# A change to a kernel

A Trainium2 kernel in raw Bass. Each change is traced through the code before it is run; then its result is given, and at the end why.

## The inputs

From the reference program:

~~~python
kernel_name = 'mk_perceiver_d1_seqx_r8_48fa9b'
~~~

The reference program's inputs, by name, type and shape:

~~~text
x: float32 [1, 128, 256]
ctx_2048: float32 [1, 2048, 256]
mask_BxS2_bk0: bool [1, 2048]
L0_xattn_norm_w: float32 [256]
L0_xattn_wq: float32 [256, 256]
L0_xattn_wk: float32 [256, 256]
L0_xattn_wv: float32 [256, 256]
L0_xattn_wo: float32 [256, 256]
L0_xattn_wg: float32 [256, 256]
L0_attn_Wq: float32 [256, 256]
L0_attn_Wk: float32 [256, 256]
L0_attn_Wv: float32 [256, 256]
L0_attn_Wo: float32 [256, 256]
L0_attn_bo: float32 [256]
L0_attn_lq1: float32 [8]
L0_attn_lq2: float32 [8]
L0_attn_lk1: float32 [8]
L0_attn_lk2: float32 [8]
L0_ffn_gate_weight: float32 [8, 256]
L0_ffn_gate_up_proj: float32 [8, 1024, 256]
L0_ffn_down_proj: float32 [8, 256, 512]
~~~

## The kernel

This version passes the check below. Parts that the changes do not touch are left out, as marked.

~~~python
from contextlib import ExitStack
import numpy as np
import concourse.bass as bass
from concourse import mybir
F32 = mybir.dt.float32
F32R = mybir.dt.float32r
U8 = mybir.dt.uint8
ALU = mybir.AluOpType
ACT = mybir.ActivationFunctionType
AX = mybir.AxisListType
P = 128
T = 128
C = 256
KC = C // P
S = 2048
NH, HD = 16, 16
PAIRS = NH // 2
ROWS = 2 * HD * 3
ONES_ROW, MASK_ROW = ROWS, ROWS + 1
KROWS = ROWS + 2
BANK = 512
KCH = S // BANK
KRING = 5
KB = S // P
HALF = 2 * BANK
NPIECE = NH * S // HALF
CHUNKS = PAIRS * KB // 2
PT = 6
ROUNDS = 13
TAIL = 4 * ROUNDS
LAG = 2
VW = 32
D2 = HD // 2
SUB = 2 * NH
E, I = 8, 512
IC = I // P
POOL_HI = 4
POOL_D = 5
POOL_COLS = (HD // 2 - POOL_D) * 2 * NH
MASKED = -float(2.0 ** 100)
FLOOR = -float(2.0 ** 96)
FMAX = 3.4028234663852886e38
LAM_INIT = 0.8 - 0.6 * float(np.exp(-0.3 * 12))
LN_EPS, RMS_EPS = 1e-5, 1e-6
C_M0, C_M1, C_S0, C_S1, C_KS, C_KB, C_EPS = range(7)
C_ID = 8
C_SEL = C_ID + P
C_TRI = C_SEL + 64
C_ALL = C_TRI + E * E
# ... lines 50 to 65 left out
def perceiver_layer(nc, x, ctxT, mask2, cst, norm_w, wk, wv, wqg, wo, wqkv, wo2, bo, lams, wr, wgu, wdn, out):
    with ExitStack() as ctx:
        def sb(name, shape, dt=F32):
            return ctx.enter_context(nc.sbuf_tensor(name, shape, dt))
        def sem(name):
            return ctx.enter_context(nc.semaphore(name))
        base = (nc.sbuf_base + 63) // 64 * 64
        KIB = 1024
        arena = sb("arena", [P, 160 * KIB // 4 + 16])
        def at(name, shape, kib, dt=F32):
            return nc.alloc_sbuf_tensor_at(name, shape, dt, offset=base + kib * KIB)
# ... lines 77 to 82 left out
        k_lo = at("k_lo", [P, 2, S], 112, F32R)
        probs = [at(f"probs{i}", [P, BANK], kib) for i, kib in enumerate((128, 130, 132, 134, 150, 158))]
        qneg = at("qneg", [KROWS, 2, PAIRS, T], 128, F32R)
        qstack = at("qstack", [P, PAIRS, 2, T], 136, F32R)
# ... lines 87 to 108 left out
        wv_s, wv_hi, wv_lo = sb("wv_s", [P, KC, C]), sb("wv_hi", [P, KC, C], F32R), sb("wv_lo", [P, KC, C], F32R)
        wo_s, wo2_s = sb("wo_s", [P, KC, C]), sb("wo2_s", [P, KC, C])
        bo_s, lam_s, wr_s = sb("bo_s", [P, C]), sb("lam_s", [P, 4, D2]), sb("wr_s", [P, KC, E])
        warm_out = sb("warm_out", [P, 1])
        warm, power = sb("warm", [P, P]), sb("power", [P, 1])
# ... lines 114 to 116 left out
        gate = sb("gate", [P, C])
        part_max, row_max = sb("part_max", [P, NPIECE]), sb("row_max", [P, 2, ONES_ROW + 1])
        acc_s = sb("acc_s", [P, PAIRS, T])
        den, rden = sb("den", [P, NH]), sb("rden", [P, NH])
        wo_hi, wo_lo, wo2_hi, wo2_lo = wk_hi, wk_lo, wv_hi, wv_lo
        o1 = sb("o1", [P, NH, HD])
        o1f = o1[:].rearrange("p h d -> p (h d)")
        oT_hi, oT_lo = sb("oT_hi", [P, KC, T], F32R), sb("oT_lo", [P, KC, T], F32R)
        x1b = sb("x1b", [P, C])
        x1T_hi, x1T_lo = sb("x1T_hi", [P, KC, T], F32R), sb("x1T_lo", [P, KC, T], F32R)
        qd, kd, vd = sb("qd", [P, D2, SUB]), sb("kd", [P, D2 - POOL_D, SUB]), sb("vd", [P, NH, HD])
        xsum, msq, qscale = sb("xsum", [P, 2]), sb("msq", [P, 2]), sb("qscale", [P, 1])
        half_rstd, half_var = sb("half_rstd", [P, 1]), sb("half_var", [P, 1])
        smax, ssum, srec = sb("smax", [P, SUB]), sb("ssum", [P, SUB]), sb("srec", [P, SUB])
        dif, dif1 = sb("dif", [P, NH, NH]), sb("dif1", [P, NH, NH])
        lsum, lexp, nlam = sb("lsum", [P, 2]), sb("lexp", [P, 2]), sb("nlam", [P, 1])
        sq, ssq, rms = sb("sq", [P, NH, HD]), sb("ssq", [P, NH]), sb("rms", [P, NH])
        x2 = sb("x2", [P, C])
        x2T_hi, x2T_lo = x1T_hi, x1T_lo
        x1c = x2c = h2
        lg, rk, rk2 = sb("lg", [P, E]), sb("rk", [P, E, E]), sb("rk2", [P, E, E])
        rank, lmax, lex, wsel, wsum = sb("rank", [P, E]), sb("lmax", [P, 1]), sb("lex", [P, E]), sb("wsel", [P, E]), sb("wsum", [P, 2])
        ps = ctx.enter_context(nc.psum_tensor("ps", [P, 8, BANK], F32))
        ld = {n: sem("loaded_" + n) for n in
              ("x", "cst", "wk", "wv", "wqg", "nw", "mask", "wo", "wqkv", "wo2", "small")}
        ld_ctx = [sem(f"loaded_ctx{i}") for i in range(KCH)]
        ld_first = sem("loaded_ctx0_second_half")
        ld_gu = [sem(f"loaded_gate_up{e}") for e in range(E)]
        ld_dn = [sem(f"loaded_down{e}") for e in range(E)]
        kst_loaded = [sem(f"kstack_loaded{p}") for p in range(PAIRS)]
        out_saved = sem("out_saved")
        vchain, achain, pchain = sem("vector_chain"), sem("scalar_chain"), sem("pool_chain")
        warm_in = sem("warm_in")
        wk_split, wv_split = sem("wk_split"), sem("wv_split")
        ctx_hi_done, ctx_lo_done = sem("ctx_hi_done"), sem("ctx_lo_done")
        kproj, k_hi_done, k_lo_done = sem("k_projected"), sem("k_hi_done"), sem("k_lo_done")
        vproj, v_kept = sem("v_projected"), sem("v_kept")
        v_pads, max_pads = sem("v_pads"), sem("row_max_pads")
        kst_const = sem("kstack_constant_rows")
        var_ready, rstd_ready = sem("variance_ready"), sem("rstd_ready")
        xn_ready, xT_ready, xT_kept = sem("xn_ready"), sem("xT_ready"), sem("xT_kept")
        qg_proj, q_kept, q_rows = sem("query_gate_projected"), sem("q_kept"), sem("q_constant_rows")
        q_tok_kept, q_turned, g_kept = sem("q_of_tokens_kept"), sem("q_turned"), sem("gate_kept")
        piece, piece_max, rowmax = sem("piece_scored"), sem("piece_max"), sem("row_max_ready")
        mx_turned, mx_kept = sem("max_turned"), sem("max_kept")
        scored, expd, weighed = sem("chunk_scored"), sem("chunk_exp"), sem("chunk_weighed")
        acc_kept, z_ready, o_ready = sem("acc_kept"), sem("z_ready"), sem("o_ready")
        oT_ready, oT_kept, wo_done = sem("oT_ready"), sem("oT_kept"), sem("wo_done")
        k_again, sums_open = sem("keys_for_pool_projected"), sem("score_sums_opened")
        qkv_done, q2_kept, v2_kept = sem("qkv_done"), sem("q2_kept"), sem("v2_kept")
        pool_part, pool_dif, pool_pv = sem("score_part_by_pool"), sem("diff_part_by_pool"), sem("pv_part_by_pool")
        srec_ready, qscale_ready = sem("softmax_scale_ready"), sem("query_scale_ready")
        half_rstd_ready = sem("half_rstd_ready")
        w_split = sem("late_weights_split")
        oT_rest, x1T_rest = sem("oT_rest_kept"), sem("x1T_rest_kept")
        lam_in, lam_exp = sem("lambda_in"), sem("lambda_exp")
        dve_part, s_done = sem("score_part"), sem("scores_done")
        shifted_ready, sexp = sem("shifted_ready"), sem("scores_exp")
        dif_ready, pv_part, pv_done = sem("diff_ready"), sem("pv_part"), sem("pv_done")
        root_kept = sem("root_kept")
        sq_done = sem("square_done")
        logit_done, lg_ready, lex_done = sem("logits_done"), sem("logits_ready"), sem("logits_exp")
        gu_done, th_done = sem("gate_up_done"), sem("tanh_done")
        h_done, h_turned, x2T_rest = sem("hidden_done"), sem("hidden_turned"), sem("x2T_rest_kept")
        gu_hi_pool = sem("gate_up_hi_by_pool")
        gu_hi_done, gu_lo_done = sem("gate_up_hi_done"), sem("gate_up_lo_done")
        h_hi_done, h_lo_done = sem("hidden_hi_done"), sem("hidden_lo_done")
        dn_hi_done, dn_lo_done = sem("down_hi_done"), sem("down_lo_done")
        y_done, out_ready = sem("down_done"), sem("out_ready")
        block = ctx.enter_context(nc.Block())
        def acc_place(p):
            return (6, slice(0, T)) if p == PAIRS - 1 else (6 + p // 4, slice((p % 4) * T, (p % 4 + 1) * T))
        def score_bank(g):
            return 4 + g % 2 if g < TAIL else (4, 5, 1, 2)[(g - TAIL) % 4]
        def max_bank(p):
            return 7 if p <= PAIRS // 2 else 6
        def stack(p):
            return kstack[p // 4][:, p % 4, :]
        @block.sync
        def _(sp):
            def load(dst, src, name):
                sp.dma_start(dst, src).then_inc(ld[name], 16)
            def load_context(i):
                sl = slice(i * BANK, (i + 1) * BANK)
                sp.dma_start(ctx_raw[:, :, sl], ctxT[:, :, sl]).then_inc(ld_ctx[i], 16)
# ... lines 202 to 211 left out
            load(wo_s[:], wo, "wo")
            load(wo2_s[:], wo2, "wo2")
            def load_stack(p):
                m, own = p // 4, slice(32 * (p % 4), 32 * (p % 4) + 32)
                for part, tile in enumerate((k_hi, k_hi, k_lo)):
                    sp.dma_start(stack(p)[32 * part:32 * part + 32].bitcast(F32),
                                 tile[own, m, :].bitcast(F32)).then_inc(kst_loaded[p], 16)
            sp.wait_ge(k_hi_done, 2 * KCH - 1)
# ... lines 220 to 223 left out
            load(wqkv_s[:], wqkv, "wqkv")
            for dst, src in ((bo_s, bo), (lam_s, lams), (wr_s, wr)):
                load(dst[:], src, "small")
            load_stack(2)
# ... lines 228 to 233 left out
            def load_gate_up(e):
                sp.dma_start(gu_w[e][:], wgu[e]).then_inc(ld_gu[e], 16)
            def load_down(e):
                sp.dma_start(dn_w[e][:], wdn[e]).then_inc(ld_dn[e], 16)
# ... lines 238 to 250 left out
            for n in range(3):
                sp.wait_ge(gu_done, n + 1)
                load_down(2 * n + 2)
                load_down(2 * n + 3)
            sp.wait_ge(out_ready, 1)
            sp.dma_start(out, x2[:]).then_inc(out_saved, 16)
            sp.wait_ge(out_saved, 16)
        @block.scalar
        def _(act):
# ... lines 260 to 263 left out
            def context_hi(i):
                sl = slice(i * BANK, (i + 1) * BANK)
                act.wait_ge(ld_ctx[i], 16)
                for kc in range(KC):
                    if i == 0 and kc == 1:
                        act.wait_ge(ld_first, 16)
                    nc.scalar.activation(ctx_hi[:, kc, sl], ctx_raw[:, kc, sl], ACT.Copy).then_inc(ctx_hi_done, 1)
            def key_hi(i):
                ch, m = divmod(i, 2)
                act.wait_ge(kproj, i + 1)
                nc.scalar.activation(k_hi[:, m, ch * BANK:(ch + 1) * BANK], ps[:, i % KRING, :],
                                     ACT.Copy).then_inc(k_hi_done, 1)
# ... lines 276 to 287 left out
            def keep_max(p):
                act.wait_ge(mx_turned, p + 1)
                nc.scalar.activation(qstack[ONES_ROW:ONES_ROW + 1, p, :, :],
                                     ps[ONES_ROW:ONES_ROW + 1, max_bank(p), 0:2 * T].rearrange("o (j t) -> o j t", j=2),
                                     ACT.Copy, scale=-1.0).then_inc(mx_kept, 1)
# ... lines 293 to 301 left out
            def keep_heads(half):
                act.wait_ge(oT_ready, half + 1)
                nc.scalar.activation(oT_hi[:, half, :], ps[:, 3, half * T:(half + 1) * T], ACT.Copy).then_inc(oT_kept, 1)
            for g in range(CHUNKS):
                act.wait_ge(scored, g + 1)
# ... lines 307 to 314 left out
            def gate_up_hi(e, parts=range(KC)):
                act.wait_ge(ld_gu[e], 16)
                for kc in parts:
                    nc.scalar.activation(gu_hi[e][:, kc, :], gu_w[e][:, kc, :], ACT.Copy).then_inc(gu_hi_done, 1)
            def down_hi(e):
                act.wait_ge(ld_dn[e], 16)
                if e == 1:
                    act.wait_ge(qkv_done, 3)
                nc.scalar.activation(dn_hi[e][:], dn_w[e][:], ACT.Copy).then_inc(dn_hi_done, 1)
# ... lines 324 to 352 left out
            act.wait_ge(oT_ready, 3)
            nc.scalar.activation(oT_hi[:], ps[:, 1, 0:C].rearrange("p (c t) -> p c t", c=KC), ACT.Copy).then_inc(oT_kept, 1)
            act.wait_ge(achain, 2)
            nc.scalar.activation(warm_out[:], warm[:, 0:1], ACT.Exp).then_inc(achain, 1)
# ... lines 357 to 360 left out
            def tanh(e):
                act.wait_ge(gu_done, e + 1)
                if e >= 2:
                    act.wait_ge(h_turned, e - 1)
                if e == 0:
                    act.wait_ge(half_rstd_ready, 1)
                nc.scalar.activation(th[:, e % 2, :], ps[:, 4 + e % 2, :], ACT.Tanh,
                                     scale=half_rstd[:, 0:1]).then_inc(th_done, 1)
            def hidden_hi(e):
                act.wait_ge(h_turned, e + 1)
                if e >= 2:
                    act.wait_ge(y_done, e - 1)
                nc.scalar.activation(h_hi[:, e % 2, :], ps[:, 2 + e % 2, :], ACT.Copy).then_inc(h_hi_done, 1)
# ... lines 374 to 383 left out
        def _(pool):
            chain = [0]
            def link(ins):
                chain[0] += 1
                ins.then_inc(pchain, 1)
                pool.wait_ge(pchain, chain[0])
            nc.gpsimd.memset(warm[:], 0.0).then_inc(warm_in, 1)
            nc.gpsimd.memset(power[:], -0.5).then_inc(warm_in, 1)
            nc.gpsimd.memset(row_max[:], 0.0).then_inc(max_pads, 1)
            pool.wait_ge(warm_in, 2)
            def root(col, src, scale, eps):
                link(nc.gpsimd.tensor_scalar(rstd[:, col:col + 1], src, scale, eps, ALU.mult, ALU.add))
                nc.gpsimd.tensor_tensor(rstd[:, col:col + 1], rstd[:, col:col + 1], power[:],
                                        ALU.pow).then_inc(rstd_ready, 1)
            def const_rows(p):
                r = slice(ONES_ROW, KROWS)
                nc.gpsimd.tensor_scalar(stack(p)[r], mask_u8[r, :], cs[r, C_KS:C_KS + 1], cs[r, C_KB:C_KB + 1],
                                        ALU.mult, ALU.add).then_inc(kst_const, 1)
                pool.wait_ge(kst_const, p + 1)
            pool.wait_ge(var_ready, 1)
            root(0, mv[:, 0, 1:2], 1.0 + RMS_EPS, LN_EPS * RMS_EPS)
            pool.wait_ge(rstd_ready, 1)
            pool.wait_ge(ld["wv"], 16)
            link(nc.gpsimd.tensor_copy(wv_hi[:], wv_s[:]))
            nc.gpsimd.tensor_tensor(wv_lo[:], wv_s[:], wv_hi[:].bitcast(F32), ALU.subtract).then_inc(wv_split, 1)
            pool.wait_ge(wv_split, 1)
            link(nc.gpsimd.memset(qstack[ONES_ROW:KROWS, :, :, :].bitcast(F32), 1.0))
            nc.gpsimd.memset(qstack[ONES_ROW:ONES_ROW + 1, :, :, :].bitcast(F32), 0.0).then_inc(q_rows, 1)
            pool.wait_ge(q_rows, 1)
            pool.wait_ge(ld["mask"], 16)
            pool.wait_ge(ld["cst"], 16)
            const_rows(0)
            const_rows(1)
            pool.wait_ge(ctx_lo_done, KC * KCH)
            pool.wait_ge(ctx_hi_done, KC * KCH)
            nc.gpsimd.memset(vals[:, :, :, HD:HD + 1], 1.0).then_inc(v_pads, 1)
            nc.gpsimd.memset(vals[:, :, :, HD + 1:VW], 0.0).then_inc(v_pads, 1)
            pool.wait_ge(v_pads, 2)
            const_rows(2)
            const_rows(3)
            def split(n, name, w, hi, lo):
                pool.wait_ge(ld[name], 16)
                link(nc.gpsimd.tensor_copy(hi, w[:]))
                nc.gpsimd.tensor_tensor(lo, w[:], hi.bitcast(F32), ALU.subtract).then_inc(w_split, 1)
                pool.wait_ge(w_split, n)
            pool.wait_ge(kproj, 2 * KCH)
            split(1, "wo", wo_s, wo_hi[:], wo_lo[:])
            pool.wait_ge(vproj, KB)
            for p in range(4, PAIRS):
                const_rows(p)
            split(2, "wqkv", wqkv_s, wqkv_hi[:], wqkv_lo[:])
            split(3, "wo2", wo2_s, wo2_hi[:], wo2_lo[:])
            def gate_up_lo(e, parts=range(KC)):
                for kc in parts:
                    if e >= POOL_HI:
                        pool.wait_ge(gu_hi_done, KC * (e - POOL_HI) + kc + 1)
                    nc.gpsimd.tensor_tensor(gu_lo[e][:, kc, :], gu_w[e][:, kc, :], gu_hi[e][:, kc, :].bitcast(F32),
                                            ALU.subtract).then_inc(gu_lo_done, 1)
            def down_lo(e):
                pool.wait_ge(dn_hi_done, e + 1)
                nc.gpsimd.tensor_tensor(dn_lo[e][:], dn_w[e][:], dn_hi[e][:].bitcast(F32),
                                        ALU.subtract).then_inc(dn_lo_done, 1)
            for e in range(POOL_HI):
                pool.wait_ge(ld_gu[e], 16)
                for kc in range(KC):
                    nc.gpsimd.tensor_copy(gu_hi[e][:, kc, :], gu_w[e][:, kc, :]).then_inc(gu_hi_pool, 1)
                pool.wait_ge(gu_hi_pool, KC * (e + 1))
                gate_up_lo(e)
            pool.wait_ge(w_split, 3)
            gate_up_lo(4, (0,))
# ... lines 454 to 457 left out
            def product(half, d):
                rows = slice(half * NH, (half + 1) * NH)
                return nc.gpsimd.tensor_tensor(prod[d][:, half * BANK:(half + 1) * BANK].rearrange("p (a b) -> p a b", a=NH),
                                               qd[:, d, rows].unsqueeze(2).broadcast_to([P, NH, SUB]),
                                               kd[:, d - POOL_D, :].unsqueeze(1).broadcast_to([P, NH, SUB]), ALU.mult)
            pool.wait_ge(q2_kept, 2)
            product(1, 5).then_inc(pool_part, 1)
            for half in range(2):
                cols = slice(half * BANK, (half + 1) * BANK)
                link(product(half, 6))
                link(product(half, 7))
                nc.gpsimd.tensor_tensor(prod[6][:, cols], prod[6][:, cols], prod[7][:, cols], ALU.add).then_inc(pool_part, 1)
            gate_up_lo(5)
            pool.wait_ge(srec_ready, 1)
# ... lines 472 to 475 left out
            def weighted(h, dst):
                heads = slice(h, h + 2)
                return nc.gpsimd.tensor_tensor(dst.rearrange("p (h a d) -> p h a d", h=2, a=NH),
                                               dif[:, :, heads].rearrange("p a h -> p h a").unsqueeze(3).broadcast_to([P, 2, NH, HD]),
                                               vd[:, heads, :].unsqueeze(2).broadcast_to([P, 2, NH, HD]), ALU.mult)
            weighted(10, prod[2][:, 0:BANK]).then_inc(pool_pv, 1)
            weighted(12, prod[2][:, BANK:2 * BANK]).then_inc(pool_pv, 1)
            link(weighted(14, prod[3][:, 0:BANK]))
            nc.gpsimd.tensor_tensor(prod[3][:, 0:C], prod[3][:, 0:C], prod[3][:, C:2 * C], ALU.add).then_inc(pool_pv, 1)
            down_lo(0)
            down_lo(1)
# ... lines 487 to 496 left out
        def _(pe):
            def split_product(dst, a_hi, a_lo, b_hi, b_lo, ready=lambda n, kc: None):
                for n, (a, b) in enumerate(((a_hi, b_hi), (a_lo, b_hi), (a_hi, b_lo))):
                    for kc in range(KC):
                        ready(n, kc)
                        last = nc.tensor.matmul(dst, a(kc), b(kc), start=(kc == 0 and n == 0),
                                                stop=(kc == KC - 1 and n == 2))
                return last
            def key_projection(i):
                ch, m = divmod(i, 2)
                def ready(n, kc):
                    if m == 0 and n == 0:
                        pe.wait_ge(ctx_hi_done, KC * ch + kc + 1)
                    if m == 0 and n == 2:
                        pe.wait_ge(ctx_lo_done, KC * ch + kc + 1)
                    if i == 0 and n == 1 and kc == 0:
                        pe.wait_ge(wk_split, 2)
# ... lines 514 to 534 left out
            def turn(bank, src):
                for kc in range(KC):
                    last = nc.tensor.transpose(ps[:, bank, kc * T:(kc + 1) * T], src[:, kc * P:(kc + 1) * P], ident)
                return last
            def project(dst, lhs, w, cols):
                for kc in range(KC):
                    last = nc.tensor.matmul(dst, lhs[:, kc, :], w[:, kc, cols], start=(kc == 0), stop=(kc == KC - 1))
                return last
            def project_split(dst, hi, lo, w_hi, w_lo, cols, lo_ready=None):
                for n, (a, w) in enumerate(((hi, w_hi), (hi, w_lo), (lo, w_hi))):
                    if n == 2 and lo_ready is not None:
                        pe.wait_ge(*lo_ready)
                    for kc in range(KC):
                        last = nc.tensor.matmul(dst, a[:, kc, :], w[:, kc, cols], start=(n == 0 and kc == 0),
                                                stop=(n == 2 and kc == KC - 1))
                return last
            def keep_clock(n, bank=0, a=ident):
                for _ in range(n):
                    nc.tensor.matmul(ps[:, bank, 0:P], a, a, start=True, stop=True)
# ... lines 554 to 573 left out
            def turn_max(p):
                pe.wait_ge(rowmax, 2 * p + 2)
                if p >= 5:
                    pe.wait_ge(acc_kept, 1)
                for j in range(2):
                    last = nc.tensor.transpose(ps[0:ONES_ROW + 1, max_bank(p), j * T:(j + 1) * T], row_max[:, j, :],
                                               ident)
                last.then_inc(mx_turned, 1)
# ... lines 582 to 615 left out
            for i in range(4):
                key_projection(i)
            pe.wait_ge(xn_ready, 1)
            pe.wait_ge(ld["cst"], 16)
            turn(7, h2).then_inc(xT_ready, 1)
            key_projection(4)
            pe.wait_ge(xT_kept, 1)
            pe.wait_ge(ld["wqg"], 16)
            project(ps[:, 5, :], xnT, wqg_s, slice(0, 2 * C)).then_inc(qg_proj, 1)
            key_projection(5)
# ... lines 626 to 640 left out
            def sum_keys(first, end):
                for p in range(first, end):
                    last = nc.tensor.matmul(ps[:, 0, p * 64:(p + 1) * 64], acc_s[:, p, :],
                                            cs[:, C_SEL:C_SEL + 64], start=True, stop=True)
                return last
            def turn_heads(half):
                pe.wait_ge(o_ready, half + 1)
                nc.tensor.transpose(ps[:, 3, half * T:(half + 1) * T], o1f[:, half * P:(half + 1) * P],
                                    ident).then_inc(oT_ready, 1)
            def weigh_until(first, end):
                for g in range(first, end):
                    weigh(g)
# ... lines 653 to 663 left out
            def score_until(first, end):
                for g in range(first, end):
                    score(g)
# ... lines 667 to 679 left out
            def open_sum(half):
                return nc.tensor.matmul(ps[:, 6 + half, :], ident, wo_s[:].rearrange("p k c -> p (k c)"), start=True,
                                        stop=False, skip_group_check=True)
            pe.wait_ge(w_split, 1)
            open_sum(0)
            turn_heads(1)
            keep_clock(3, 4)
            pe.wait_ge(oT_kept, 2)
            project_split(ps[:, 2, 0:C], oT_hi, oT_lo, wo_hi, wo_lo, slice(0, C), (oT_rest, 2)).then_inc(wo_done, 1)
            open_sum(1).then_inc(sums_open, 1)
            keep_clock(2)
            pe.wait_ge(xn_ready, 2)
            turn(3, x1c).then_inc(xT_ready, 1)
            keep_clock(4)
            pe.wait_ge(w_split, 2)
            pe.wait_ge(xT_kept, 2)
# ... lines 696 to 701 left out
            def add_score(half, sem, count, buf, last=False):
                pe.wait_ge(sem, count)
                return nc.tensor.matmul(ps[:, 6 + half, :], ident, prod[buf][:, half * BANK:(half + 1) * BANK],
                                        start=False, stop=last, skip_group_check=True)
            add_score(0, dve_part, 2, 1)
            add_score(0, dve_part, 3, 2)
# ... lines 708 to 711 left out
            add_score(0, pool_part, 2, 6)
            add_score(0, dve_part, 7, 4, last=True).then_inc(s_done, 1)
            add_score(1, dve_part, 8, 3)
            add_score(1, dve_part, 9, 4)
            add_score(1, pool_part, 3, 6, last=True).then_inc(s_done, 1)
            keep_clock(18)
            def add_heads(sem, count, src, first=False, last=False):
                pe.wait_ge(sem, count)
                blocks = range(src.shape[-1] // C)
                for h in blocks:
                    ins = nc.tensor.matmul(ps[:, 0, 0:C], ident, src[:, h * C:(h + 1) * C],
                                           start=first and h == 0, stop=last and h == blocks[-1])
                return ins
            add_heads(pv_part, 1, prod[0][:, 0:BANK], first=True)
            add_heads(pv_part, 2, prod[0][:, BANK:2 * BANK])
            add_heads(pool_pv, 1, prod[2][:, 0:BANK])
            add_heads(pv_part, 3, prod[1][:, 0:BANK])
            add_heads(pool_pv, 2, prod[2][:, BANK:2 * BANK])
            add_heads(pv_part, 4, prod[1][:, BANK:BANK + C], last=True).then_inc(pv_done, 1)
            keep_clock(8, 3)
            pe.wait_ge(o_ready, 3)
            turn(1, o1f).then_inc(oT_ready, 1)
            keep_clock(4, 3)
            pe.wait_ge(w_split, 3)
            pe.wait_ge(oT_kept, 3)
            project_split(ps[:, 2, 0:C], oT_hi, oT_lo, wo2_hi, wo2_lo, slice(0, C), (oT_rest, 3)).then_inc(wo_done, 1)
            keep_clock(5)
            pe.wait_ge(xn_ready, 3)
            turn(3, x2c).then_inc(xT_ready, 1)
            keep_clock(4)
            pe.wait_ge(xT_kept, 3)
            def logits():
                pe.wait_ge(ld["small"], 48)
                for n, part in enumerate((x2T_hi, x2T_lo)):
                    for kc in range(KC):
                        last = nc.tensor.matmul(ps[:, 1, 0:E], part[:, kc, :].bitcast(F32), wr_s[:, kc, :],
                                                start=(n == 0 and kc == 0), stop=(n == 1 and kc == KC - 1))
                last.then_inc(logit_done, 1)
            def gate_up(e):
                pe.wait_ge(gu_lo_done, KC * (e + 1))
                if e >= 2:
                    pe.wait_ge(h_done, e - 1)
                for half in range(2):
                    last = project_split(ps[:, 4 + 2 * half + e % 2, :], x2T_hi, x2T_lo, gu_hi[e], gu_lo[e],
                                         slice(half * I, (half + 1) * I), (x2T_rest, 1))
                    if e == 0 and half == 0:
                        logits()
                last.then_inc(gu_done, 1)
            def turn_hidden(e):
                pe.wait_ge(h_done, e + 1)
                if e >= 2:
                    pe.wait_ge(h_lo_done, e - 1)
                for ic in range(IC):
                    last = nc.tensor.transpose(ps[:, 2 + e % 2, ic * T:(ic + 1) * T], th[:, e % 2, ic * P:(ic + 1) * P],
                                               ident)
                last.then_inc(h_turned, 1)
            def down(e, first=0, end=3):
                for n, (a, b) in enumerate(((h_hi, dn_hi), (h_hi, dn_lo), (h_lo, dn_hi))):
                    if not first <= n < end:
                        continue
# ... lines 772 to 778 left out
                    for ic in range(IC):
                        last = nc.tensor.matmul(ps[:, 0, 0:C], a[:, e % 2, ic * T:(ic + 1) * T], b[e][:, ic, :],
                                                start=(e == 0 and n == 0 and ic == 0),
                                                stop=(e == E - 1 and n == 2 and ic == IC - 1))
                if end == 3:
                    last.then_inc(y_done, 1)
# ... lines 785 to 795 left out
        def _(dve):
            chain = [0]
            def link(ins):
                chain[0] += 1
                ins.then_inc(vchain, 1)
                dve.wait_ge(vchain, chain[0])
            dve.wait_ge(ld["wk"], 16)
            nc.vector.tensor_copy(wk_hi[:], wk_s[:]).then_inc(wk_split, 1)
            dve.wait_ge(wk_split, 1)
            nc.vector.tensor_tensor(wk_lo[:], wk_s[:], wk_hi[:].bitcast(F32), ALU.subtract).then_inc(wk_split, 1)
            def context_rest(i):
                sl = slice(i * BANK, (i + 1) * BANK)
                for kc in range(KC):
                    dve.wait_ge(ctx_hi_done, KC * i + kc + 1)
                    nc.vector.tensor_tensor(ctx_lo[:, kc, sl], ctx_raw[:, kc, sl], ctx_hi[:, kc, sl].bitcast(F32),
                                            ALU.subtract).then_inc(ctx_lo_done, 1)
            def key_rest(i):
                ch, m = divmod(i, 2)
                dve.wait_ge(k_hi_done, i + 1)
                sl = slice(ch * BANK, (ch + 1) * BANK)
                nc.vector.tensor_tensor(k_lo[:, m, sl], ps[:, i % KRING, :], k_hi[:, m, sl].bitcast(F32),
                                        ALU.subtract).then_inc(k_lo_done, 1)
            def add_and_sum(out, a, b, n):
                link(nc.vector.tensor_tensor_reduce(out=out, in0=a, in1=b, scale=1.0, scalar=0.0, op0=ALU.add, op1=ALU.add,
                                                    accum_out=xsum[:, n:n + 1]))
            def centre(out, src, n):
                return nc.vector.scalar_tensor_tensor(out, xsum[:, n:n + 1].broadcast_to([P, C]), -1.0 / C, src,
                                                      ALU.mult, ALU.add)
            def mean_square(src, n):
                nc.vector.tensor_tensor_reduce(out=junk[:], in0=src, in1=src, scale=1.0 / C, scalar=0.0, op0=ALU.mult,
                                               op1=ALU.add, accum_out=msq[:, n:n + 1]).then_inc(var_ready, 1)
            def moments(n, src):
                link(nc.vector.bn_stats(stat[:, n, :], src))
                nc.vector.bn_aggr(mv[:, n, :], stat[:, n, :]).then_inc(var_ready, 1)
            context_rest(0)
            dve.wait_ge(ld["x"], 16)
            moments(0, xs[:])
            context_rest(1)
# ... lines 834 to 836 left out
            nc.vector.tensor_scalar(h2[:], xs[:], mv[:, 0, 0:1], rstd[:, 0:1], ALU.subtract,
                                    ALU.mult).then_inc(xn_ready, 1)
            context_rest(2)
            key_rest(1)
            dve.wait_ge(xT_ready, 1)
            dve.wait_ge(ld["nw"], 16)
            for kc in range(KC):
                last = nc.vector.tensor_scalar(xnT[:, kc, :], ps[:, 7, kc * T:(kc + 1) * T], nw[:, kc:kc + 1], None,
# ... lines 845 to 851 left out
            def query_stacks(half):
# ... lines 853 to 855 left out
                for j in range(2):
                    nc.vector.tensor_scalar(qneg[0:ROWS, j, pairs], qp, cs[0:ROWS, C_S0 + j:C_S0 + j + 1], None,
                                            ALU.mult).then_inc(vchain, 1)
                chain[0] += 2
                dve.wait_ge(vchain, chain[0])
                for j in range(2):
                    nc.vector.scalar_tensor_tensor(qstack[0:ROWS, pairs, j, :], qp, cs[0:ROWS, C_M0 + j:C_M0 + j + 1],
                                                   qneg[0:ROWS, j, pairs].bitcast(F32), ALU.mult,
                                                   ALU.add).then_inc(q_kept, 1)
            query_stacks(0)
            key_rest(7)
            query_stacks(1)
            def reduce_piece(a):
                dve.wait_ge(piece, a + 1)
                nc.vector.tensor_reduce(part_max[:, a:a + 1], ps[:, 2 * (a % 2):2 * (a % 2) + 2, :], AX.XY,
                                        ALU.max).then_inc(piece_max, 1)
                if a % 2 == 1:
# ... lines 873 to 880 left out
            def normalise(half):
                hs = slice(8 * half, 8 * half + 8)
                dve.wait_ge(z_ready, half + 1)
                z = ps[:, 0, half * C:(half + 1) * C].rearrange("p (h w) -> p h w", h=8)
                link(nc.vector.tensor_scalar(den[:, hs], z[:, :, HD], 1e-30, None, ALU.max))
                link(nc.vector.reciprocal(rden[:, hs], den[:, hs]))
                nc.vector.tensor_tensor(o1[:, hs, :], z[:, :, 0:HD], rden[:, hs].unsqueeze(2).broadcast_to([P, 8, HD]),
                                        ALU.mult).then_inc(o_ready, 1)
            def keep_rest(half):
                dve.wait_ge(oT_kept, half + 1)
                nc.vector.tensor_tensor(oT_lo[:, half, :], ps[:, 3, half * T:(half + 1) * T],
                                        oT_hi[:, half, :].bitcast(F32), ALU.subtract).then_inc(oT_rest, 1)
            for a in range(NPIECE):
                reduce_piece(a)
                if a == 7:
                    dve.wait_ge(g_kept, 1)
                    link(nc.vector.tensor_scalar(gate[:], gate[:], 0.5, 0.5, ALU.mult, ALU.add))
                if a == 9:
                    dve.wait_ge(ld["small"], 48)
                    for n in range(2):
                        nc.vector.tensor_tensor_reduce(out=junk[:, n * D2:(n + 1) * D2], in0=lam_s[:, 2 * n, :],
                                                       in1=lam_s[:, 2 * n + 1, :], scale=1.0, scalar=0.0, op0=ALU.mult,
                                                       op1=ALU.add, accum_out=lsum[:, n:n + 1]).then_inc(lam_in, 1)
                if a == 23:
                    dve.wait_ge(weighed, CHUNKS // 2)
                    nc.vector.tensor_copy(acc_s[:, 0:4, :], ps[:, 6, :].rearrange("p (c t) -> p c t", c=4)).then_inc(acc_kept, 1)
            dve.wait_ge(weighed, CHUNKS - 8)
            nc.vector.tensor_copy(acc_s[:, 4:7, :], ps[:, 7, 0:3 * T].rearrange("p (c t) -> p c t", c=3)).then_inc(acc_kept, 1)
            normalise(0)
            dve.wait_ge(weighed, CHUNKS)
            nc.vector.tensor_copy(acc_s[:, 7, :], ps[:, 6, 0:T]).then_inc(acc_kept, 1)
            keep_rest(0)
            dve.wait_ge(lam_exp, 1)
            link(nc.vector.tensor_scalar(nlam[:], lexp[:, 1:2], lexp[:, 0:1], LAM_INIT, ALU.subtract, ALU.subtract))
            normalise(1)
            keep_rest(1)
            dve.wait_ge(wo_done, 1)
            link(nc.vector.tensor_tensor(ps[:, 2, 0:C], ps[:, 2, 0:C], gate[:], ALU.mult))
            x1 = ps[:, 2, C:2 * C]
            add_and_sum(x1, ps[:, 2, 0:C], xs[:], 0)
            centre(x1c[:], x1, 0).then_inc(xn_ready, 1)
            dve.wait_ge(xn_ready, 2)
            mean_square(x1c[:], 0)
            def rest(lo, hi, bank, kept, count, done):
                dve.wait_ge(kept, count)
                nc.vector.tensor_tensor(lo[:], ps[:, bank, 0:C].rearrange("p (c t) -> p c t", c=KC),
                                        hi[:].bitcast(F32), ALU.subtract).then_inc(done, 1)
            nc.vector.tensor_tensor(x1b[:], x1, bo_s[:], ALU.add).then_inc(vchain, 1)
            chain[0] += 1
            rest(x1T_lo, x1T_hi, 3, xT_kept, 2, x1T_rest)
            dve.wait_ge(rstd_ready, 2)
            nc.vector.tensor_scalar(qscale[:], rstd[:, 1:2], rstd[:, 1:2], D2 ** -0.5, ALU.mult,
                                    ALU.mult).then_inc(qscale_ready, 1)
            dve.wait_ge(q2_kept, 1)
            dve.wait_ge(qkv_done, 2)
            def product(half, d, dst):
                rows = slice(half * NH, (half + 1) * NH)
                return nc.vector.tensor_tensor(dst.rearrange("p (a b) -> p a b", a=NH),
                                               qd[:, d, rows].unsqueeze(2).broadcast_to([P, NH, SUB]),
                                               ps[:, 5, d * SUB:(d + 1) * SUB].unsqueeze(1).broadcast_to([P, NH, SUB]),
                                               ALU.mult)
            def part(half, d):
                return prod[d][:, half * BANK:(half + 1) * BANK]
            def pair_of_products(half, d, bank):
                own = part(half, d + 1)
                product(half, d, ps[:, bank, :]).then_inc(vchain, 1)
                product(half, d + 1, own).then_inc(vchain, 1)
                chain[0] += 2
                dve.wait_ge(vchain, chain[0])
                nc.vector.tensor_tensor(own, ps[:, bank, :], own, ALU.add).then_inc(dve_part, 1)
            def scores_products():
                dve.wait_ge(sums_open, 1)
                product(0, 0, ps[:, 6, :]).then_inc(dve_part, 1)
                for d in (1, 2, 5):
                    product(0, d, part(0, d)).then_inc(dve_part, 1)
                product(1, 0, ps[:, 7, :]).then_inc(dve_part, 1)
                product(1, 1, part(1, 1)).then_inc(dve_part, 1)
                pair_of_products(0, 3, 3)
                dve.wait_ge(q2_kept, 2)
                pair_of_products(1, 2, 2)
                product(1, 4, part(1, 4)).then_inc(dve_part, 1)
            def softmax_shift(half):
                rows = slice(half * NH, (half + 1) * NH)
                sc = ps[:, 6 + half, :].rearrange("p (a k) -> p a k", k=SUB)
                dve.wait_ge(s_done, half + 1)
                top = ps[:, 3, rows]
                link(nc.vector.tensor_reduce(top, sc, AX.X, ALU.max))
                link(nc.vector.tensor_scalar(smax[:, rows], top, FMAX, -FMAX, ALU.min, ALU.max))
                nc.vector.scalar_tensor_tensor(shifted[:, rows, :], sc, FMAX,
                                               smax[:, rows].unsqueeze(2).broadcast_to([P, NH, SUB]),
                                               ALU.min, ALU.subtract).then_inc(shifted_ready, 1)
            scores_products()
            softmax_shift(0)
            softmax_shift(1)
            def softmax_scale(half):
                rows = slice(half * NH, (half + 1) * NH)
                dve.wait_ge(sexp, half + 1)
                link(nc.vector.tensor_reduce(ssum[:, rows], shifted[:, rows, :], AX.X, ALU.add))
                return nc.vector.reciprocal(srec[:, rows], ssum[:, rows])
            softmax_scale(0).then_inc(srec_ready, 1)
# ... lines 981 to 984 left out
            dve.wait_ge(pool_dif, 1)
            nc.vector.tensor_tensor(dif[:], dif[:], dif1[:], ALU.add).then_inc(dif_ready, 1)
            dve.wait_ge(dif_ready, 1)
            dve.wait_ge(v2_kept, 1)
            def weighted(h, dst):
                heads = slice(h, h + 2)
                return nc.vector.tensor_tensor(
                    dst.rearrange("p (h a d) -> p h a d", h=2, a=NH),
                    dif[:, :, heads].rearrange("p a h -> p h a").unsqueeze(3).broadcast_to([P, 2, NH, HD]),
                    ps[:, 1, h * HD:(h + 2) * HD].rearrange("p (h d) -> p h d", h=2).unsqueeze(2)
                    .broadcast_to([P, 2, NH, HD]), ALU.mult)
            weighted(0, prod[0][:, 0:BANK]).then_inc(pv_part, 1)
            weighted(2, prod[0][:, BANK:2 * BANK]).then_inc(pv_part, 1)
            own = prod[1][:, 0:BANK]
            weighted(4, ps[:, 2, :]).then_inc(vchain, 1)
            weighted(6, own).then_inc(vchain, 1)
            chain[0] += 2
            dve.wait_ge(vchain, chain[0])
            nc.vector.tensor_tensor(own, ps[:, 2, :], own, ALU.add).then_inc(pv_part, 1)
            own = prod[1][:, BANK:BANK + C]
            link(weighted(8, ps[:, 3, :]))
            dve.wait_ge(pool_pv, 3)
            link(nc.vector.tensor_tensor(own, ps[:, 3, 0:C], prod[3][:, 0:C], ALU.add))
            nc.vector.tensor_tensor(own, ps[:, 3, C:2 * C], own, ALU.add).then_inc(pv_part, 1)
            dve.wait_ge(sq_done, 1)
            nc.vector.tensor_reduce(ssq[:], sq[:], AX.X, ALU.add).then_inc(var_ready, 1)
            dve.wait_ge(root_kept, 1)
            link(nc.vector.reciprocal(rms[:], rms[:]))
            nc.vector.scalar_tensor_tensor(o1[:], ps[:, 0, 0:C].rearrange("p (h d) -> p h d", h=NH), rstd[:, 1:2],
                                           rms[:].unsqueeze(2).broadcast_to([P, NH, HD]), ALU.mult,
                                           ALU.mult).then_inc(o_ready, 1)
            rest(oT_lo, oT_hi, 1, oT_kept, 3, oT_rest)
            dve.wait_ge(wo_done, 2)
            add_and_sum(x2[:], ps[:, 2, 0:C], x1b[:], 1)
            centre(x2c[:], x2[:], 1).then_inc(xn_ready, 1)
            dve.wait_ge(xn_ready, 3)
            mean_square(x2c[:], 1)
            rest(x2T_lo, x2T_hi, 3, xT_kept, 3, x2T_rest)
            dve.wait_ge(rstd_ready, 3)
            nc.vector.tensor_scalar(half_rstd[:], rstd[:, 2:3], 0.5, None, ALU.mult).then_inc(half_rstd_ready, 1)
            link(nc.vector.tensor_scalar(half_var[:], rstd[:, 2:3], rstd[:, 2:3], 0.5, ALU.mult, ALU.mult))
            dve.wait_ge(logit_done, 1)
            link(nc.vector.tensor_scalar(lg[:], ps[:, 1, 0:E], rstd[:, 2:3], None, ALU.mult))
            link(nc.vector.tensor_reduce(lmax[:], lg[:], AX.X, ALU.max))
            nc.vector.tensor_scalar(lex[:], lg[:], lmax[:, 0:1], None, ALU.subtract).then_inc(lg_ready, 1)
            mine, other = lg[:].unsqueeze(2).broadcast_to([P, E, E]), lg[:].unsqueeze(1).broadcast_to([P, E, E])
            link(nc.vector.tensor_tensor(rk[:], other, mine, ALU.is_gt))
            link(nc.vector.tensor_tensor(rk2[:], other, mine, ALU.is_equal))
            link(nc.vector.tensor_tensor(rk2[:], rk2[:], cs[:, C_TRI:C_ALL].rearrange("p (i j) -> p i j", i=E), ALU.mult))
            link(nc.vector.tensor_tensor(rk[:], rk[:], rk2[:], ALU.add))
            link(nc.vector.tensor_reduce(rank[:], rk[:], AX.X, ALU.add))
            dve.wait_ge(lex_done, 1)
            link(nc.vector.scalar_tensor_tensor(wsel[:], rank[:], 2.0, lex[:], ALU.is_lt, ALU.mult))
            link(nc.vector.tensor_reduce(wsum[:, 0:1], wsel[:], AX.X, ALU.add))
            link(nc.vector.reciprocal(wsum[:, 1:2], wsum[:, 0:1]))
            link(nc.vector.tensor_scalar(wsel[:], wsel[:], wsum[:, 1:2], half_var[:, 0:1], ALU.mult, ALU.mult))
            def hidden(e):
                own = th[:, e % 2, :]
                dve.wait_ge(th_done, e + 1)
                link(nc.vector.scalar_tensor_tensor(own, own, 1.0, ps[:, 4 + e % 2, :], ALU.add, ALU.mult))
                nc.vector.scalar_tensor_tensor(own, own, wsel[:, e:e + 1], ps[:, 6 + e % 2, :], ALU.mult,
                                               ALU.mult).then_inc(h_done, 1)
            def hidden_lo(e):
                dve.wait_ge(h_hi_done, e + 1)
                nc.vector.tensor_tensor(h_lo[:, e % 2, :], ps[:, 2 + e % 2, :], h_hi[:, e % 2, :].bitcast(F32),
                                        ALU.subtract).then_inc(h_lo_done, 1)
            hidden(0)
            for e in range(E):
                if e + 1 < E:
                    hidden(e + 1)
                hidden_lo(e)
            dve.wait_ge(y_done, E)
            nc.vector.tensor_tensor(x2[:], x2[:], ps[:, 0, 0:C], ALU.add).then_inc(out_ready, 1)
def _turned(w, rows=slice(None)):
    w = np.asarray(w)[rows]
    return np.ascontiguousarray(w.T.reshape(-1, P, w.shape[0]).transpose(1, 0, 2))
def kernel(**inputs):
    import concourse.bacc as _bacc
    from concourse.bass_utils import run_bass_kernel_spmd as _run
    a = {k: np.asarray(v) for k, v in inputs.items()}
    sub = np.arange(C).reshape(NH, D2, 2).transpose(1, 2, 0).reshape(-1)
    wqkv = np.concatenate([_turned(a["L0_attn_Wq"], sub), _turned(a["L0_attn_Wk"], sub), _turned(a["L0_attn_Wv"])], axis=2)
    lams = np.stack([a["L0_attn_lq1"], a["L0_attn_lk1"], a["L0_attn_lq2"], a["L0_attn_lk2"]])
    gu = a["L0_ffn_gate_up_proj"]
    dn = a["L0_ffn_down_proj"]
    arrays = {
        "x": a["x"][0],
        "ctxT": _turned(a["ctx_2048"][0]),
        "mask2": np.broadcast_to(a["mask_BxS2_bk0"], (2, S)),
        "cst": constants(),
        "norm_w": a["L0_xattn_norm_w"].reshape(KC, P).T,
# ... lines 1076 to 1079 left out
        "wqkv": wqkv,
        "wo2": _turned(a["L0_attn_Wo"]),
        "bo": np.broadcast_to(a["L0_attn_bo"], (P, C)),
        "lams": np.broadcast_to(lams, (P, 4, D2)),
# ... lines 1084 to 1089 left out
    for name, v in arrays.items():
        v = np.ascontiguousarray(v)
        feed[f"in_{name}"] = v
        args.append(nc.dram_tensor(f"in_{name}", v.shape, mybir.dt.from_np(v.dtype), kind="ExternalInput").ap())
    out = nc.dram_tensor("out_0", (T, C), F32, kind="ExternalOutput").ap()
# ... lines 1095 to 1098 left out
~~~

## The check

Each version is built for the chip and then run in the instruction-level simulator with its race detector on. The run must end, and the outputs must be finite and agree with the reference within bounds. A version can fail by a data race, a semaphore race, a deadlock, NaN or inf, wrong values, a read of memory that it has not written, or a refusal by the build. The simulator fills memory that was never written with NaN and refuses most reads of bytes that still belong to an earlier tile.

## Change 1, to the kernel above

~~~diff
--- before.py
+++ after.py
@@ -132,6 +132,7 @@
         lsum, lexp, nlam = sb("lsum", [P, 2]), sb("lexp", [P, 2]), sb("nlam", [P, 1])
         sq, ssq, rms = sb("sq", [P, NH, HD]), sb("ssq", [P, NH]), sb("rms", [P, NH])
         x2 = sb("x2", [P, C])
+        wo2_mean, bo_mean, x2_mean = sb("wo2_mean", [P, KC]), sb("bo_mean", [P, 1]), sb("x2_mean", [P, 1])
         x2T_hi, x2T_lo = x1T_hi, x1T_lo
         x1c = x2c = h2
         lg, rk, rk2 = sb("lg", [P, E]), sb("rk", [P, E, E]), sb("rk2", [P, E, E])
@@ -168,6 +169,7 @@
         srec_ready, qscale_ready = sem("softmax_scale_ready"), sem("query_scale_ready")
         half_rstd_ready = sem("half_rstd_ready")
         w_split = sem("late_weights_split")
+        wo2_centred, x2_mean_done = sem("wo2_centred"), sem("x2_mean_projected")
         oT_rest, x1T_rest = sem("oT_rest_kept"), sem("x1T_rest_kept")
         lam_in, lam_exp = sem("lambda_in"), sem("lambda_exp")
         dve_part, s_done = sem("score_part"), sem("scores_done")
@@ -432,6 +434,7 @@
             for p in range(4, PAIRS):
                 const_rows(p)
             split(2, "wqkv", wqkv_s, wqkv_hi[:], wqkv_lo[:])
+            pool.wait_ge(wo2_centred, 2)
             split(3, "wo2", wo2_s, wo2_hi[:], wo2_lo[:])
             def gate_up_lo(e, parts=range(KC)):
                 for kc in parts:
@@ -735,7 +738,11 @@
             pe.wait_ge(w_split, 3)
             pe.wait_ge(oT_kept, 3)
             project_split(ps[:, 2, 0:C], oT_hi, oT_lo, wo2_hi, wo2_lo, slice(0, C), (oT_rest, 3)).then_inc(wo_done, 1)
-            keep_clock(5)
+            for n, part in enumerate((oT_hi, oT_lo)):
+                for kc in range(KC):
+                    last = nc.tensor.matmul(ps[:, 2, C:C + 1], part[:, kc, :].bitcast(F32), wo2_mean[:, kc:kc + 1],
+                                            start=(n == 0 and kc == 0), stop=(n == 1 and kc == KC - 1), skip_group_check=True)
+            last.then_inc(x2_mean_done, 1)
             pe.wait_ge(xn_ready, 3)
             turn(3, x2c).then_inc(xT_ready, 1)
             keep_clock(4)
@@ -901,6 +908,19 @@
                         nc.vector.tensor_tensor_reduce(out=junk[:, n * D2:(n + 1) * D2], in0=lam_s[:, 2 * n, :],
                                                        in1=lam_s[:, 2 * n + 1, :], scale=1.0, scalar=0.0, op0=ALU.mult,
                                                        op1=ALU.add, accum_out=lsum[:, n:n + 1]).then_inc(lam_in, 1)
+                if a == 11:
+                    dve.wait_ge(ld["wo2"], 16)
+                    link(nc.vector.tensor_reduce(wo2_mean[:], wo2_s[:], AX.X, ALU.add))
+                    link(nc.vector.tensor_scalar(wo2_mean[:], wo2_mean[:], -1.0 / C, None, ALU.mult))
+                if a in (13, 15):
+                    kc = (a - 13) // 2
+                    nc.vector.tensor_scalar(wo2_s[:, kc, :], wo2_s[:, kc, :], wo2_mean[:, kc:kc + 1], None,
+                                            ALU.add).then_inc(wo2_centred, 1)
+                if a == 17:
+                    link(nc.vector.tensor_reduce(bo_mean[:], bo_s[:], AX.X, ALU.add))
+                    link(nc.vector.tensor_scalar(bo_mean[:], bo_mean[:], 1.0 / C, None, ALU.mult))
+                if a == 19:
+                    link(nc.vector.tensor_scalar(bo_s[:], bo_s[:], bo_mean[:, 0:1], None, ALU.subtract))
                 if a == 23:
                     dve.wait_ge(weighed, CHUNKS // 2)
                     nc.vector.tensor_copy(acc_s[:, 0:4, :], ps[:, 6, :].rearrange("p (c t) -> p c t", c=4)).then_inc(acc_kept, 1)
@@ -925,9 +945,11 @@
                 dve.wait_ge(kept, count)
                 nc.vector.tensor_tensor(lo[:], ps[:, bank, 0:C].rearrange("p (c t) -> p c t", c=KC),
                                         hi[:].bitcast(F32), ALU.subtract).then_inc(done, 1)
-            nc.vector.tensor_tensor(x1b[:], x1, bo_s[:], ALU.add).then_inc(vchain, 1)
+            nc.vector.tensor_tensor(x1b[:], x1c[:], bo_s[:], ALU.add).then_inc(vchain, 1)
             chain[0] += 1
             rest(x1T_lo, x1T_hi, 3, xT_kept, 2, x1T_rest)
+            nc.vector.scalar_tensor_tensor(x2_mean[:], xsum[:, 0:1], 1.0 / C, bo_mean[:], ALU.mult, ALU.add).then_inc(vchain, 1)
+            chain[0] += 1
             dve.wait_ge(rstd_ready, 2)
             nc.vector.tensor_scalar(qscale[:], rstd[:, 1:2], rstd[:, 1:2], D2 ** -0.5, ALU.mult,
                                     ALU.mult).then_inc(qscale_ready, 1)
@@ -1015,11 +1037,14 @@
                                            ALU.mult).then_inc(o_ready, 1)
             rest(oT_lo, oT_hi, 1, oT_kept, 3, oT_rest)
             dve.wait_ge(wo_done, 2)
-            add_and_sum(x2[:], ps[:, 2, 0:C], x1b[:], 1)
-            centre(x2c[:], x2[:], 1).then_inc(xn_ready, 1)
+            dve.wait_ge(vchain, chain[0])
+            nc.vector.tensor_tensor(x2c[:], ps[:, 2, 0:C], x1b[:], ALU.add).then_inc(xn_ready, 1)
             dve.wait_ge(xn_ready, 3)
             mean_square(x2c[:], 1)
             rest(x2T_lo, x2T_hi, 3, xT_kept, 3, x2T_rest)
+            dve.wait_ge(x2_mean_done, 1)
+            nc.vector.tensor_tensor(x2_mean[:], x2_mean[:], ps[:, 2, C:C + 1], ALU.subtract).then_inc(vchain, 1)
+            chain[0] += 1
             dve.wait_ge(rstd_ready, 3)
             nc.vector.tensor_scalar(half_rstd[:], rstd[:, 2:3], 0.5, None, ALU.mult).then_inc(half_rstd_ready, 1)
             link(nc.vector.tensor_scalar(half_var[:], rstd[:, 2:3], rstd[:, 2:3], 0.5, ALU.mult, ALU.mult))
@@ -1054,7 +1079,8 @@
                     hidden(e + 1)
                 hidden_lo(e)
             dve.wait_ge(y_done, E)
-            nc.vector.tensor_tensor(x2[:], x2[:], ps[:, 0, 0:C], ALU.add).then_inc(out_ready, 1)
+            nc.vector.scalar_tensor_tensor(x2[:], x2c[:], x2_mean[:, 0:1], ps[:, 0, 0:C], ALU.add,
+                                           ALU.add).then_inc(out_ready, 1)
 def _turned(w, rows=slice(None)):
     w = np.asarray(w)[rows]
     return np.ascontiguousarray(w.T.reshape(-1, P, w.shape[0]).transpose(1, 0, 2))
~~~

### Trace

1. The diff, in order.
 - New SBUF tensors `wo2_mean` [P,2], `bo_mean` [P,1], `x2_mean` [P,1].
 - New semaphores `wo2_centred`, `x2_mean_done`.
 - Pool: a wait `wo2_centred` >= 2 before `split(3, "wo2", ...)`.
 - PE: `keep_clock(5)` (bank 0) becomes four fp32 matmuls into `ps[:, 2, C:C+1]`, the last incrementing `x2_mean_done`.
 - DVE piece loop: at a = 11, 13, 15, 17, 19, the mean of `wo2_s`, its centring, the mean of `bo_s`, its centring.
 - DVE: `x1b` is built from `x1c` instead of `x1`; a new write of `x2_mean`.
 - DVE: `add_and_sum` plus `centre` for x2 becomes one add from `ps[:, 2, 0:C]` into `x2c`; later `x2_mean` subtracts `ps[:, 2, C:C+1]`.
 - DVE: the final output is `x2c + x2_mean + ps[:, 0, 0:C]`.

2. The arithmetic. `_turned` gives wo2 as [P, KC, out], so `tensor_reduce(wo2_mean[:], wo2_s[:], AX.X, ALU.add)` sums over the 256 outputs and gives [P,2]. Scaled by -1/256 it is minus the mean, and adding it to each `wo2_s[:, kc, :]` centres each input row's outputs. `x1c` and `bo_s` are centred too, so `x2c` = x2 - mean(x2). The mean is `xsum[:,0]`/C + mean(bo) + o·mean(wo2); the PE product gives minus the last term and `ALU.subtract` restores the sign. `xsum[:,0]` is the sum of x1, written by `add_and_sum(x1, ..., 0)`. The values agree.

3. Are the centred weights ordered? At a = 11, `dve.wait_ge(ld["wo2"], 16)` precedes the reduce, and both operations go through `link`, which waits on `vchain`. The trips a = 13 and 15 give kc = 0 and 1, each incrementing `wo2_centred`, for a total of 2. Pool waits for 2 before reading `wo2_s`, so both slices are complete. PE reads `wo2_mean` after `w_split` >= 3, which follows Pool's wait; the chain DVE, Pool, PE orders that read. Closed.

4. Is `bo_s` loaded at a = 17? The DVE passed `dve.wait_ge(ld["small"], 48)` at a = 9, which covers all three small loads. Each operation at 17 and 19 is linked. The only printed reader is `x1b`, later on the DVE. Closed.

5. Can the new Pool wait close a cycle? Pool has already done `const_rows(4..7)`, `split(1)` and `split(2)` when it stops. The DVE needs pieces 0 to 15 to reach the second increment. PE's printed demands for Pool work beyond this point are `w_split` 3 and `gu_lo_done`, both after all scoring. Parts of `score`, `max_piece`, `weigh` and the sync queue are left out; no printed line makes pieces 0 to 15 wait for `gate_up_lo` or `w_split` 3. No cycle appears.

6. Is `x1c` intact when `x1b` reads it, and when `x2c` overwrites it? They are one buffer, `x1c = x2c = h2`. `dve.wait_ge(xn_ready, 2)` completes the centring before `x1b`. PE's transpose of `x1c` is complete before `xT_kept` reaches 2, for which `rest(x1T_lo, ...)` waits. `dve.wait_ge(vchain, chain[0])` stands before the new add, so `x1b` and the first `x2_mean` are complete. `xn_ready` then becomes 3, as `pe.wait_ge(xn_ready, 3)` expects. At the end `h2` must still hold `x2c`; its allocation is left out, and no printed later line writes it.

7. Is `x2_mean` chained? The first write increments `vchain` with `chain[0] += 1`; `xsum` was linked. The subtraction follows the x2c-side wait on `vchain`, and waits for `x2_mean_done`. The subsequent `link(... half_var ...)` waits past it before the final `scalar_tensor_tensor`. Only one tensor input of that instruction is in PSUM, with `x2c` in SBUF and `x2_mean` a [P,1] scalar. `x2` is first written there, before sync's output DMA on `out_ready`. Legal and ordered.

8. The four new matmuls. `part[:, kc, :].bitcast(F32)` against an F32 [P,1] operand matches the fp32 form of `logits`. `oT_lo` is ready, since `project_split` waited for `(oT_rest, 3)`. `start=True` on the first clears the written bits of bank 2, not data, so the finished sums in columns 0..255 survive. Column 256 gets -o·mean. The values are right if nothing collides.

9. Does anything else touch bank 2 while those matmuls write it? PE issues
`project_split(ps[:, 2, 0:C], ..., (oT_rest, 3)).then_inc(wo_done, 1)`
and then, with no wait, `nc.tensor.matmul(ps[:, 2, C:C + 1], ...)` four times. `wo_done` reaches 2 on the last projection matmul, before these four complete. The DVE, after `dve.wait_ge(wo_done, 2)`, waits only for its own `vchain`, then runs
`nc.vector.tensor_tensor(x2c[:], ps[:, 2, 0:C], x1b[:], ALU.add)`.
That reads bank 2, all 128 partitions, while PE writes bank 2, all 128 partitions.

10. Does any line order the two? `x2_mean_done` is awaited by the DVE only after `rest(x2T_lo, x2T_hi, 3, xT_kept, 3, x2T_rest)`, far after the read. In the other direction, PE's `pe.wait_ge(xn_ready, 3)` stands after the four matmuls. So neither comes before the other.

11. Do disjoint columns excuse it? The bytes are apart: 0..1023 against 1024..1027 within the 2 KiB bank. The Trainium skill's page on PSUM says that a TensorE write and a VectorE access to the same bank and 32-partition quadrant at once raise a collision even on disjoint columns, and that guarding goes by bank, not address. The columns do not excuse it.

12. Is the overlap real in time? Four matmuls with fresh fp32 stationary operands follow immediately on the increment that releases the DVE, whose 256-column PSUM read starts at about the same time. The replaced `keep_clock(5)` wrote bank 0, which the DVE was not reading then. The later turn goes to bank 3 and the next `keep_clock(4)` to bank 0; the new block is the one that stays in bank 2.

13. Remaining places. The later DVE read of `ps[:, 2, C:C+1]` has its wait. PE's next printed write to bank 2 is `turn_hidden(0)`, after `h_done` 1, which comes behind that read on the DVE. The removed `keep_clock` carried no waits. SBUF growth is a few small tensors.

14. Weighing. Arithmetic, centring, Pool order and `x2_mean` chain all hold. The one fault is step 9: bank 2 is written by PE for the mean column while the DVE, released by `wo_done` alone, reads columns 0..255 of the same bank. No semaphore separates them, and the timing puts them together. The forecast is a PSUM bank conflict, a data race; a pass remains possible only if the two windows happen to miss each other and disjoint bytes are not compared by bank.

Verdict before the run: it fails with a data race (chance of passing: 17 in 100).

### Result

The version failed with a data race.

~~~text
PsumBankConflict: PSUM bank conflict (core 0): DVE READ(ps) and the earlier PE WRITE(ps) both use PSUM bank 2, partitions 0-31, and nothing orders them: the earlier instruction is PE instruction #752 and engine DVE is only synchronized with PE instructions through #748.
Prior Instruction I-1780 :  PE Matmult out=[dt.float32@ps_set+1280:[[4096, 128], [1, 1]]] in=[dt.float32@wo2_mean_set+1:[[2, 128], [1, 1]], dt.float32@oT_lo_set+128:[[256, 128], [1, 128]]] start_tensor_calc=False stop_tensor_calc=True tile_size=(128, 128) tile_position=(0, 0)  update:S[x2_mean_projected]++1
Current Instruction I-2396 : DVE TensorTensor wait:S[vector_chain]>=39 out=[dt.float32@h2_set:[[256, 128], [1, 256]]] in=[dt.float32@ps_set+1024:[[4096, 128], [1, 256]], dt.float32@x1b_set:[[256, 128], [1, 256]]] op=AluOpType.add  update:S[xn_ready]++1
~~~

## Trying a fix

Steps 9 and 10 found this fault. PE #752 is the last mean matmul, updating `x2_mean_projected` and writing bank 2. The DVE TensorTensor I-2396 reads that bank knowing PE only through #748, the projection's end. It needs `x2_mean_done` before that read; waiting keeps the existing placement.

~~~diff
--- before.py
+++ after.py
@@ -1038,4 +1038,5 @@
             rest(oT_lo, oT_hi, 1, oT_kept, 3, oT_rest)
             dve.wait_ge(wo_done, 2)
+            dve.wait_ge(x2_mean_done, 1)
             dve.wait_ge(vchain, chain[0])
             nc.vector.tensor_tensor(x2c[:], ps[:, 2, 0:C], x1b[:], ALU.add).then_inc(xn_ready, 1)
@@ -1043,5 +1044,4 @@
             mean_square(x2c[:], 1)
             rest(x2T_lo, x2T_hi, 3, xT_kept, 3, x2T_rest)
-            dve.wait_ge(x2_mean_done, 1)
             nc.vector.tensor_tensor(x2_mean[:], x2_mean[:], ps[:, 2, C:C + 1], ALU.subtract).then_inc(vchain, 1)
             chain[0] += 1
~~~

The last mean matmul increments `x2_mean_done` on completion, so both later DVE reads of bank 2 follow all four writes. PE needs nothing from the DVE between the projection and that increment, so no cycle arises. The next printed bank 2 write waits for `h_done`, behind both reads. Counts and space stay unchanged. The remaining risk is a second fault the early stop hid, perhaps in left-out lines using `h2`; a pass is likely. Chance of passing: 90 in 100.

The patched version passed the check.

The run confirms that awaiting `x2_mean_done` before the `x2c` add orders both later DVE reads of bank 2 after the mean matmuls, and it shows no second fault; the patched version was not run on a chip. The patch cures the fault. It gives up the overlap of the add with these matmuls. A column in a bank that neither the DVE nor ScalarE touches meanwhile could keep it, if later PE writes there were ordered after the column's read.

## Why change 1 failed

Two engines must be ordered per PSUM bank and 32-partition quadrant, even where their columns are disjoint. The rule is in the message and in the Trainium skill's page on PSUM. Before the change the increment of `wo_done` sat on the last PE write to bank 2 ahead of the DVE's read, and `keep_clock(5)` after it wrote bank 0, so `dve.wait_ge(wo_done, 2)` was enough.

On a chip an actual overlap raises `PSUM_COLLISION`, and a colliding read mostly returns wrong data, so this is more than a checker's objection. How often these two would overlap is not run.

The trace in hindsight. Steps 9 to 11 decided it, and they hold. Step 5 is false in one sentence: PE's printed demands for Pool work beyond the new wait also include `pool_part` and `pool_pv`, in `add_score` and `add_heads`. Those waits too stand after the pieces in PE's order, so its conclusion holds. Step 12's timing was a likelihood, and the result does not settle it, because the checker objects to missing order. Step 14's allowance that bytes might not be compared by bank is settled: the checker goes by bank and partitions. Steps 5 and 6 leaned on left-out lines (scoring order, the allocation of `h2`); the patched version keeps the centring and the late `x2c` read, so the simulator accepts both there.

To carry over. When matmuls are added after the one that carries a semaphore increment and they write the same PSUM bank and quadrant, check whether the engine released by that increment reads or writes there before it waits for the added ones; disjoint columns do not separate them.
